# A change to a kernel

A Trainium2 kernel in raw Bass. Each change is traced through the code before it is run; then its result is given, and at the end why.

## The inputs

From the reference program:

~~~python
kernel_name = 'mk_decoder_postln_d4_seqx_r8_3918d8'
~~~

The reference program's inputs, by name, type and shape:

~~~text
x: float32 [8, 128, 256]
ctx_2048: float32 [8, 128, 256]
mask_BxS2_bk0: bool [8, 128]
L0_attn_w_qkv: float32 [3072, 256]
L0_attn_w_proj: float32 [256, 2048]
L0_xattn_Wq: float32 [512, 256]
L0_xattn_Wk: float32 [256, 64]
L0_xattn_Wv: float32 [256, 64]
L0_xattn_Wsk: float32 [256, 64]
L0_xattn_Wsv: float32 [256, 64]
L0_xattn_Wo: float32 [256, 256]
L0_ffn_weight: float32 [256, 256]
L0_ffn_lora_A: float32 [8, 16, 256]
L0_ffn_lora_B: float32 [8, 256, 16]
L0_ffn_router_w: float32 [8, 256]
L1_attn_Wq: float32 [256, 2048]
L1_attn_Wk: float32 [256, 2048]
L1_attn_Wv: float32 [256, 2048]
L1_attn_Wo: float32 [2048, 256]
L1_attn_lambda_init: float32 [16]
L1_xattn_gamma: float32 []
L1_ffn_gate_w: float32 [32, 256]
L1_ffn_Wg: float32 [32, 256, 96]
L1_ffn_Wu: float32 [32, 256, 96]
L1_ffn_Wd: float32 [32, 96, 256]
L1_ffn_cWg: float32 [16, 256, 128]
L1_ffn_cWu: float32 [16, 256, 128]
L1_ffn_cWd: float32 [16, 128, 256]
L2_attn_Wq: float32 [256, 256]
L2_attn_bq: float32 [256]
L2_attn_Wk: float32 [256, 256]
L2_attn_bk: float32 [256]
L2_attn_Wv: float32 [256, 256]
L2_attn_bv: float32 [256]
L2_attn_Wo: float32 [256, 256]
L2_attn_bo: float32 [256]
L2_xattn_w: float32 [256]
L2_xattn_u: float32 [256]
L2_ffn_Wg: float32 [16, 256]
L2_ffn_W1: float32 [16, 176, 256]
L2_ffn_W2: float32 [16, 256, 176]
L2_ffn_W3: float32 [16, 176, 256]
L2_ffn_W1s: float32 [352, 256]
L2_ffn_W2s: float32 [256, 352]
L2_ffn_W3s: float32 [352, 256]
L3_attn_in_proj_w: float32 [256, 1024]
L3_attn_conv_w: float32 [512, 1, 4]
L3_attn_conv_b: float32 [512]
L3_attn_x_proj_w: float32 [512, 160]
L3_attn_dt_proj_w: float32 [128, 512]
L3_attn_dt_proj_b: float32 [512]
L3_attn_out_proj_w: float32 [512, 256]
L3_attn_A_log: float32 [512, 16]
L3_attn_D_param: float32 [512]
L3_ffn_gate_w: float32 [8, 256]
L3_ffn_w1: float32 [8, 128, 256]
L3_ffn_w2: float32 [8, 256, 128]
L3_ffn_w3: float32 [8, 128, 256]
L3_ffn_sw1: float32 [128, 256]
L3_ffn_sw2: float32 [256, 128]
L3_ffn_sw3: float32 [128, 256]
~~~

## The kernel

This version passes the check below. Parts that the changes do not touch are left out, as marked.

~~~python
from collections import namedtuple
from contextlib import ExitStack
import numpy as np
import concourse.bass as bass
from concourse import mybir
F32 = mybir.dt.float32
F32R = mybir.dt.float32r
BF16 = mybir.dt.bfloat16
U16 = mybir.dt.uint16
I32 = mybir.dt.int32
U8 = mybir.dt.uint8
ALU = mybir.AluOpType
# ... lines 13 to 16 left out
CLAMP = 17.0
SLOTW = 4096
LAYERS = (0, 1, 2, 3, 4, 5, 6, 7, 8, 9, 10, 11)
SM = {}
SMN = 0
for _n, _w in (("r0", 16), ("r1", 64), ("r2", 32), ("r3", 16), ("lam", 16), ("gam", 1), ("bq", 2), ("bqr", 2), ("bk", 2),
               ("bkr", 2), ("bv", 256), ("bo", 256), ("w", 2), ("u", 2), ("cw", 16), ("cb", 4), ("db", 4), ("al", 64),
               ("dp", 4)):
    SM[_n] = (SMN, SMN + _w)
    SMN += _w
CF = {}
CFN = 0
for _n, _w in (("id", 128), ("bm16", 8), ("cos", 128), ("sin", 128), ("lowq", 1), ("lowk", 1)):
    CF[_n] = (CFN, CFN + _w)
    CFN += _w
CB = {}
CBN = 0
for _n, _w in (("idb", 128), ("m0", 512), ("mc", 512)):
    CB[_n] = (CBN, CBN + _w)
    CBN += _w
NSEL = 24 + 32 + 25
RF = {}
RFN = 0
for _n, _w in (("place", 1), ("row", 1), ("own", 1), ("order", 4), ("tag", 8), ("spare", 3), ("large", 32), ("small", 32), ("region", 32)):
    RF[_n] = (RFN, RFN + _w)
    RFN += _w
RB = {}
RBN = 0
for _n, _w in (("tri", 128), ("ones", 128), ("region", 32)):
    RB[_n] = (RBN, RBN + _w)
    RBN += _w
RF8 = {}
RF8N = 0
for _n, _w in (("place", 1), ("row", 1), ("own", 1), ("order", 4), ("spare", 2), ("large", 16), ("region", 16)):
    RF8[_n] = (RF8N, RF8N + _w)
    RF8N += _w
RB8 = {}
RB8N = 0
for _n, _w in (("tri", 128), ("ones", 128), ("region", 16)):
    RB8[_n] = (RB8N, RB8N + _w)
    RB8N += _w
TILES = 63
TILES8 = 47
# ... lines 60 to 65 stand in the diff
LW, SW = 640, 768
def bits(a):
    return (np.ascontiguousarray(a, np.float32).view(np.uint32) >> 16).astype(np.uint16)
def constants():
    p = np.arange(128)
    cf = np.zeros((128, CFN), np.float32)
    cf[:, CF["id"][0]:CF["id"][1]] = np.eye(128)
    cf[:, CF["bm16"][0]:CF["bm16"][1]] = 0.25 * (p[:, None] // 16 == np.arange(8)[None, :])
    d = p % 16
    j = (d % 8).astype(np.float32)
    theta = np.float32(10000.0) ** (np.float32(-2.0) * j / np.float32(16))
    ang = (np.arange(1, 129, dtype=np.float32)[None, :] * theta[:, None].astype(np.float32)).astype(np.float32)
    cf[:, CF["cos"][0]:CF["cos"][1]] = np.cos(ang)
    cf[:, CF["sin"][0]:CF["sin"][1]] = np.sin(ang) * np.where(d < 8, -1.0, 1.0)[:, None]
    cf[:, CF["lowq"][0]] = -1.0 * (p % 32 % 3 == 2)
    cf[:, CF["lowk"][0]] = -1.0 * (p % 32 % 3 == 1)
    cb = np.zeros((128, CBN), np.float32)
    cb[:, CB["idb"][0]:CB["idb"][1]] = np.eye(128)
    m0 = np.where(p[:, None] % 4 == p[None, :] % 4, 0.0, NEG)
    cb[:, CB["m0"][0]:CB["m0"][1]] = np.tile(m0, (1, 4))
    mc = np.where(p[:, None] >= p[None, :], 0.0, NEG)
    cb[:, CB["mc"][0]:CB["mc"][1]] = np.tile(mc, (1, 4))
    q = p % 32
    h4 = p // 32
    al = np.zeros((128, 8, 512), np.float32)
    slopes = np.power(np.float32(2.0), np.float32(-8.0) * np.arange(32, dtype=np.float32) / np.float32(32))
    for jb, segs in enumerate(WIN):
        for src, k0, n, col in segs:
            rel = (k0 + np.arange(n))[None, :] - (32 * jb + q)[:, None]
            ok = (rel <= 0) & (-rel < (64 if src else 32))
            for g in range(8):
                v = slopes[4 * g + h4][:, None].astype(np.float32) * rel.astype(np.float32)
                al[:, g, col:col + n] = np.where(ok, v, NEG)
    sel = np.zeros((128, NSEL, 128), np.float32)
    f = np.arange(128)
    for part in range(3):
        for i in range(24):
            sel[32 * part + (128 * i + f) // 96, i, f] = 1.0
        for i in range(32):
            sel[32 * part + i, 24 + i, f] = 1.0
        for i in range(25):
            sel[32 * part + np.minimum((128 * i + f) // 176, 16), 56 + i, f] = 1.0
    rf = np.zeros((128, RFN), np.float32)
# ... lines 109 to 146 left out
SHARED = {"read": "kept", "high": "chosen", "rowed": "counted", "scaled": "slots", "lam": "totals", "joined": "tabled",
          "gathered": "places", "oturned": "xupright", "ocopied": "xcopied", "worked": "prod", "gturned": "aturned",
          "gcopied": "acopied", "gwout": "ycopied", "softed": "dproj", "gath_a": "absexp", "gath_d": "onemore",
# ... lines 150 to 152 left out
          "sprod": "seen", "saturned": "spreadC", "sacopied": "summedup", "sdown": "logged", "sycopied": "xproj",
          "based": "squared", "spread4": "fed", "gathered4": "gatedout"}
# ... lines 155 to 157 left out
    def at(self, n):
        return self.sem, (self.base + n if n > 0 else 0)
# ... lines 160 to 162 left out
    def wait_ge(self, sem, value):
        if value > self.seen.get(sem, 0):
            self.seen[sem] = value
            self.e.wait_ge(sem, value)
# ... lines 167 to 187 left out
def build(nc, A, out):
    with ExitStack() as ctx:
# ... lines 190 to 195 left out
        Y = sb("Y", [128, 8, 256])
# ... lines 197 to 207 left out
        with nc.sbuf_tensor("WL", [128, 3 * SLOTW + 11312], F32) as WL:
            pass
        W = sb("W", [128, 3, SLOTW])
        AR0 = sb("AR0", [128, 11312])
# ... lines 212 to 232 left out
        def plain():
            return Room((AR0, 11312), (AR1, 12288))
# ... lines 235 to 287 left out
        def chunk(k):
            o = 640 if k == first_chunk[11] else 0
            return W[:, k % 3, o:o + sizes[k]]
# ... lines 291 to 378 left out
        def pe_turn(e, E, T, n=4):
# ... lines 380 to 382 left out
        class GroupedAttention:
            def __init__(self, l):
                self.l = l
                room = Room((AR0, 11312), (AR2[:, 2048:5120], 3072))
# ... lines 387 to 391 left out
                spare = Room(*[(W[:, i, 2560:4096], 1536) for i in range(3)])
# ... lines 393 to 656 left out
        class WindowAttention:
            PARTS = ((0, 0, 128), (0, 128, 512), (1, 0, 512))
            def __init__(self, l):
                self.l = l
                self.k0 = first_chunk[l]
                room = Room((AR0, 11312))
# ... lines 663 to 677 left out
                W0 = W[:, self.k0 % 3, :]
                W1 = W[:, (self.k0 + 1) % 3, :]
# ... lines 680 to 1136 left out
        class DifferenceAttention:
            SUMMED = 55
            def __init__(self, l):
                self.l = l
                room = Room((AR0, 11312), (AR2, 5120))
# ... lines 1142 to 1816 left out
        shares_sent, tables_sent = [16 * (TILES // 3 + (TILES8 + 2 - x) // 3) for x in range(3)], [0]
# ... lines 1818 to 1825 left out
        class Experts:
# ... lines 1827 to 1831 left out
            def __init__(self, l, units, free, turn, entries, scaled_in):
# ... lines 1833 to 1835 left out
                self.room = room = Room((AR0, 11312))
# ... lines 1837 to 2113 left out
        class DispatchedExperts:
            def __init__(self, l):
# ... lines 2116 to 2119 left out
                room = Room((CR[:, base + RBN:2 * 3584].bitcast(F32), (2 * 3584 - base - RBN) // 2),
                            (AR0[:, 10240:11312], 1072))
# ... lines 2122 to 2135 left out
                tiles = Room((AR0[:, 8192:10240], 2048))
# ... lines 2137 to 2140 left out
                self.G = [W[:, 2 * (b // 4), 1024 * (b % 4):1024 * (b % 4 + 1)] for b in range(8)]
                n = TILES
                self.T = stage(logits=8, kept=8, chosen=8, counted=8, ranked=8, slots=8, totals=1, tabled=1, lessmax=1, lexped=1,
                               shares=1, widened=1, startsup=1, owned=1, xupright=n, xcopied=n, gate=n, silued=n, prod=n,
                               aturned=n, acopied=n, down=n, ycopied=n, directed=n, spread4=16, gathered4=4)
# ... lines 2146 to 2168 left out
            def sp(self, e):
# ... lines 2170 to 2182 left out
                for b in range(8):
                    e.e.dma_start(self.G[b], zs[128 * TILES + 512 * b:128 * TILES + 512 * (b + 1), :].rearrange("(p j) n -> p (j n)", j=4)).then_inc(s_z[b], 16)
# ... lines 2185 to 2235 left out
            def pe_turn_a(self, e, i):
                T, a = self.T, self.a[i % 2]
                e.wait_ge(*T.prod.at(i + 1))
                e.wait_ge(*T.acopied.at(i))
# ... lines 2240 to 2242 left out
            def pe_down(self, e, i, at):
                T = self.T
                e.wait_ge(*T.acopied.at(i + 1))
                e.wait_ge(*T.ycopied.at(i))
# ... lines 2247 to 2274 left out
            def pe_gather(self, e, b):
                T, G = self.T, self.G[b].rearrange("p (j n) -> p j n", j=4)
# ... lines 2277 to 2279 left out
                for j in range(4):
                    t = e.mm(banks[b % 2][:, 0:256], self.D[b][j], G[:, j, :], j == 0, j == 3)
# ... lines 2282 to 2381 left out
            def dve_copy_a(self, e, i):
# ... lines 2383 to 2387 left out
                e.e.tensor_copy(self.aS[i % 2], o[:, 128:256]).then_inc(T.acopied.sem, 1)
# ... lines 2389 to 2410 left out
            def dve_combine(self, e, b):
                T, l, y, G = self.T, self.l, Y[:, b, :], self.G[b].rearrange("p (j n) -> p j n", j=4)
# ... lines 2413 to 2415 left out
                for j in range(4):
                    t = e.st3(y, G[:, j, :], self.share[:, b, j:j + 1], y if j else X[:, b, :], ALU.mult, ALU.add)
# ... lines 2418 to 2459 left out
            def act_copy_y(self, e, i):
# ... lines 2461 to 2464 left out
                e.e.copy(self.yg[i % 2], banks[5][:, 256 * (i % 2):256 * (i % 2 + 1)]).then_inc(T.ycopied.sem, 1)
# ... lines 2466 to 2490 left out
                    e.wait_ge(s_zero, 16 + 16 * 33)
                need_x(e, self.l, b)
                e.wait_ge(*T.slots.at(b + 1))
                for j in range(4):
                    e.e.indirect_dma_start(xs[:, :], bass.IndirectOffsetOnAxis(ap=self.rows[:, b, j:j + 1], axis=0),
                                           XX[:, b, :], None).then_inc(s_scat, 16)
            def pool_put(self, e, i):
                T = self.T
                e.wait_ge(*T.directed.at(i + 1))
                e.wait_ge(*T.ycopied.at(i + 1))
                e.e.indirect_dma_start(zs[:, :], bass.IndirectOffsetOnAxis(ap=self.dest[i % 3], axis=0), self.yg[i % 2],
                                       None).then_inc(s_put[i % 2], 16)
            def pool(self, e):
                self.pool_scatter(e, 7)
                for i in range(TILES):
                    self.pool_put(e, i)
                for b in range(4):
                    pool_rstd(e, self.l, b)
        class DispatchedSixteen:
            def __init__(self, l):
                self.l = l
                base = 2 * 4608 + 2 * RF8N
                self.rf = CR[:, 2 * 4608:base].bitcast(F32)
                self.rb = CR[:, base:base + RB8N]
                room = Room((AR1[:, 11264:12288], 1024))
                def blocks(n, dt=F32):
                    return room.take(8 * n, dt).rearrange("p (b e) -> p b e", b=8)
                self.share, self.rows = blocks(4), blocks(4).bitcast(I32)
                self.lg, self.mk, self.mS, self.ex = blocks(24), blocks(16, BF16), blocks(16), blocks(16)
                self.pad, self.cut, self.best = room.take(24), room.take(8), room.take(8)
                self.m, self.s = room.take(8), room.take(8)
                self.n, self.t, self.back, self.edge = room.take(16).bitcast(I32), room.take(16), room.take(16), room.take(17)
                self.below, self.hit = room.take(17), room.take(16)
                self.prod, self.offsets, self.tab = room.take(32), room.take(2), room.take(2).bitcast(I32)
                self.wide, self.own = room.take(128), room.take(TILES8)
                self.same, self.dest = room.ring(3, 4), [a.bitcast(I32) for a in room.ring(3, 1)]
                self.to = room.take(1)
                big = Room((AR1[:, 0:9408], 9408))
                self.S = big.take(2048).rearrange("p (b n) -> p b n", b=8)
                self.D = [big.ring(4, 128) for _ in range(8)]
                self.sg, self.a, self.aL, self.aR = big.ring(2, 176), big.ring(2, 176), big.ring(2, 128), big.ring(2, 128)
                self.shg, self.sha, self.shT = big.ring(2, 256), big.ring(2, 256), big.ring(2, 256)
                self.equal = big.take(512).rearrange("p (b j e) -> p b j e", b=8, j=4)
                rings = Room((Y[:, :, :].rearrange("p b n -> p (b n)"), 2048))
                self.xg, self.xt, self.yg = rings.ring(3, ROW), rings.ring(2, 256), rings.ring(2, 256)
                self.G = [(W[:, 0, :] if b < 4 else AR0)[:, 1024 * (b % 4):1024 * (b % 4 + 1)] for b in range(8)]
                n = TILES8
                self.T = stage(logits=8, visited=8, chosen=8, ranked=8, slots=8, totals=1, tabled=1, lessmax=1, lexped=1,
                               shares=1, widened=1, startsup=1, owned=1, xupright=n, xcopied=n, gate=n, silued=n, prod=n,
                               aturned=n, acopied=n, down=n, ycopied=n, directed=n, spread4=32, gathered4=8,
                               sgate=16, ssilued=16, sprod=16, saturned=16, sacopied=16, sdown=8, sycopied=8, based=8)
                self.router = smc("r2")
            def rfc(self, n):
                return self.rf[:, RF8[n][0]:RF8[n][1]]
            def rbc(self, n):
                return self.rb[:, RB8[n][0]:RB8[n][1]]
            def place(self, b):
                return banks[5][:, 272:288] if b < 4 else banks[2][:, 32:48] if b == 7 else banks[2][:, 0:16]
            def rank(self, b):
                return banks[5][:, 288:304] if b < 3 else banks[2][:, 48:64] if b == 7 else banks[2][:, 16:32]
            def ids(self, b):
                return XX[:, b, 256:260]
            def put(self, i):
                return s_put[i % 2], 16 * ((TILES + 1 - i % 2) // 2 + i // 2 + 1)
            def rows_in(self, i):
                return s_xg[i % 3], 16 * (TILES // 3 + i // 3 + 1)
            def sums_in(self, b):
                return s_z[b], (96 if b < 3 else 0) + 32
            def sp_front(self, e):
                e.wait_ge(*N[5].added.at(8))
                e.e.dma_start(self.rf, A["rf8"]).then_inc(s_rot, 16)
                e.e.dma_start(self.rb.bitcast(U16), A["rb8"]).then_inc(s_rot, 16)
                e.e.dma_start(CR[:, 5120:7168].bitcast(U16), A["sel"][:, 5120:7168]).then_inc(s_sel, 16)
                e.e.dma_start(WL[:, 0:SHARED8], A["ge"][:, 0:SHARED8]).then_inc(s_w8, 16)
                for o in range(SHARED8, 12288, 5056):
                    e.e.dma_start(WL[:, o:o + 5056], A["ge"][:, o:o + 5056]).then_inc(s_w8, 16)
                e.wait_ge(*layers[6].T.roped.at(8))
                e.e.dma_start(WL[:, 18944:20992], A["ge"][:, 18944:20992]).then_inc(s_large, 16)
            def sp_load(self, e, i):
                e.wait_ge(*self.T.xupright.at(i - 2))
                e.wait_ge(*self.T.directed.at(i - 2))
                at = nc.values_load(self.tab[i:i + 1, 1:2], engines=[mybir.EngineType.SP], min_val=0, max_val=32 * REGION,
                                    skip_runtime_bounds_check_because="a tile's rows lie in its expert's region")
                if i == 0:
                    e.wait_ge(s_scat, 16 * 64)
                e.e.dma_start(self.xg[i % 3], xs[bass.ds(at, 128), :]).then_inc(s_xg[i % 3], 16)
            def sp(self, e):
                e.wait_ge(*self.T.tabled.at(1))
                for i in range(TILES8):
                    self.sp_load(e, i)
                for i in (TILES8 - 2, TILES8 - 1):
                    e.wait_ge(*self.put(i))
                for b in range(8):
                    e.e.dma_start(self.G[b], zs[128 * TILES + 512 * b:128 * TILES + 512 * (b + 1), :].rearrange("(p j) n -> p (j n)", j=4)).then_inc(s_z[b], 16)
            def pe_visit(self, e, v):
                T = self.T
                e.wait_ge(s_rot, 16 * 9)
                if v >= 4:
                    e.wait_ge(*layers[6].T.exped.at(32))
                if v >= 5:
                    e.wait_ge(*T.visited.at(v))
                for b in (6, 7) if v == 7 else range(max(v - 1, 0), v):
                    e.wait_ge(*T.chosen.at(b + 1))
                    e.mm(self.rank(b), self.rbc("tri"), self.mk[:, b], True, False)
                    for x in range(b):
                        e.mm(self.rank(b), self.rbc("ones"), self.mk[:, x], False, False)
                    e.mm(self.rank(b), self.rbc("ones"), self.rbc("region"), False, True).then_inc(T.ranked.sem, 1)
                for b in (6, 7) if v == 6 else range(v, min(v + 1, 6)):
                    need_xt(e, self.l, b)
                    e.mm(self.place(b), XT[:, 0, tok(b)], self.router[:, 0:16], True, False)
                    e.mm(self.place(b), XT[:, 1, tok(b)], self.router[:, 16:32], False, True).then_inc(T.logits.sem, 1)
            def pe_totals(self, e):
                T = self.T
                e.wait_ge(*T.chosen.at(8))
                e.wait_ge(*N[7].added.at(8))
                for b in range(8):
                    t = e.mm(banks[0][:, 0:16], self.rbc("ones"), self.mk[:, b], b == 0, b == 7)
                t.then_inc(T.totals.sem, 1)
            def pe_starts(self, e):
                e.wait_ge(*self.T.widened.at(1))
                tp(e, banks[0][:, 256:256 + TILES8], self.wide[0:TILES8, :]).then_inc(self.T.startsup.sem, 1)
            def pe_shared_gate(self, e, t):
                T = self.T
                b, u = divmod(t, 2)
                e.wait_ge(s_w8, 48)
                need_xt(e, self.l, b)
                e.wait_ge(*layers[6].T.copied.at(32))
                e.wait_ge(*T.sprod.at(t - 1))
                k, o, n = (banks[4], 0, 512) if u == 0 else (banks[6][:, 0:192], 1024, 192)
                e.mm(k, XT[:, 0, tok(b)], WL[:, o:o + n], True, False)
                e.mm(k, XT[:, 1, tok(b)], WL[:, o + n:o + 2 * n], False, True).then_inc(T.sgate.sem, 1)
            def pe_shared_turn(self, e, t):
                T, a = self.T, self.sha[t % 2]
                e.wait_ge(*layers[6].T.divided.at(8))
                e.wait_ge(*T.visited.at(4))
                e.wait_ge(*T.sprod.at(t + 1))
                e.wait_ge(*T.sacopied.at(t))
                if t % 2 == 0:
                    tp(e, banks[5][:, 0:128], a[:, 0:128])
                    tp(e, banks[5][:, 128:256], a[:, 128:256]).then_inc(T.saturned.sem, 1)
                else:
                    tp(e, banks[5][0:96, 256:384], a[:, 0:96]).then_inc(T.saturned.sem, 1)
            def pe_shared_down(self, e, t):
                T, a = self.T, self.shT[t % 2]
                b, u = divmod(t, 2)
                e.wait_ge(*N[6].added.at(8))
                e.wait_ge(*T.sacopied.at(t + 1))
                e.wait_ge(*T.sycopied.at(b))
                o = banks[1][:, 256 * (b % 2):256 * (b % 2 + 1)]
                if u == 0:
                    e.mm(o, a[:, 0:128], WL[:, 1408:1664], True, False)
                    e.mm(o, a[:, 128:256], WL[:, 1664:1920], False, False)
                else:
                    e.mm(o, a[0:96, 0:128], WL[0:96, 1920:2176], False, True).then_inc(T.sdown.sem, 1)
            def pe_offset(self, i):
                return nc.values_load(self.tab[i:i + 1, 0:1], engines=[mybir.EngineType.PE], min_val=0,
                                      max_val=SHARED8 + 15 * EW, skip_runtime_bounds_check_because="offsets are made of an expert's number")
            def pe_turn_x(self, e, i):
                T = self.T
                e.wait_ge(*self.rows_in(i))
                e.wait_ge(*T.xcopied.at(i - 1))
                o = banks[6][:, 256 * (i % 2):256 * (i % 2 + 1)]
                tp(e, o[:, 0:128], self.xg[i % 3][:, 0:128])
                tp(e, o[:, 128:256], self.xg[i % 3][:, 128:256]).then_inc(T.xupright.sem, 1)
            def gates(self, i):
                return banks[2 + i % 2][:, 0:352].rearrange("p (t n) -> p t n", t=2)
            def pe_gate(self, e, i, at):
                T, x, o = self.T, self.xt[i % 2], banks[2 + i % 2][:, 0:352]
                e.wait_ge(*T.xcopied.at(i + 1))
                e.wait_ge(*T.prod.at(i - 1))
                e.mm(o, x[:, 0:128], WL[:, bass.ds(at, 352)], True, False)
                e.mm(o, x[:, 128:256], WL[:, bass.ds(at + 352, 352)], False, True).then_inc(T.gate.sem, 1)
            def pe_turn_a(self, e, i):
                T, a = self.T, self.a[i % 2]
                e.wait_ge(*T.prod.at(i + 1))
                e.wait_ge(*T.acopied.at(i))
                o = banks[4][:, 256 * (i % 2):256 * (i % 2 + 1)]
                tp(e, o[:, 0:128], a[:, 0:128])
                tp(e, o[0:48, 128:256], a[:, 128:176]).then_inc(T.aturned.sem, 1)
            def pe_down(self, e, i, at):
                T = self.T
                e.wait_ge(*T.acopied.at(i + 1))
                e.wait_ge(*T.ycopied.at(i))
                o = banks[5][:, 256 * (i % 2):256 * (i % 2 + 1)]
                e.mm(o, self.aL[i % 2], WL[:, bass.ds(at + 704, 256)], True, False)
                e.mm(o, self.aR[i % 2][0:48, :], WL[0:48, bass.ds(at + 960, 256)], False, True).then_inc(T.down.sem, 1)
            def pe_gather(self, e, b):
                T, G = self.T, self.G[b].rearrange("p (j n) -> p j n", j=4)
                e.wait_ge(*T.spread4.at(4 * b + 4))
                e.wait_ge(*self.sums_in(b))
                e.wait_ge(*N[self.l].added.at(b - 1))
                for j in range(4):
                    t = e.mm(banks[2 + b % 2][:, 0:256], self.D[b][j], G[:, j, :], j == 0, j == 3)
# ... lines 2684 to 2691 stand in the diff
                        self.pe_totals(e)
                    self.pe_shared_turn(e, t)
# ... lines 2694 to 2700 stand in the diff
                    if s == 8:
# ... lines 2702 to 2708 stand in the diff
                        self.pe_gate(e, s, at[s])
                    if s + 1 < TILES8:
                        at[s + 1] = self.pe_offset(s + 1)
# ... lines 2712 to 2717 stand in the diff
                    pe_turn_state(e, self.l, b)
            def dve_begin(self, e):
                e.e.memset(self.lg[:, :, 16:24], -BIG).then_inc(e.sem, e.up())
                e.e.memset(self.cut, -BIG).then_inc(e.sem, e.up())
                e.settle()
            def dve_visit(self, e, v):
                T = self.T
                if v < 7:
                    e.wait_ge(*T.logits.at(8 if v == 6 else v + 1))
                if v:
                    e.wait_ge(*T.ranked.at(8 if v == 7 else v))
                for b in (6, 7) if v == 7 else range(max(v - 1, 0), v):
                    t = e.tt(self.mS[:, b], self.rank(b), self.mk[:, b], ALU.mult)
                    if v < 7 or b == 6:
                        t.then_inc(e.sem, e.up())
                for b in (6, 7) if v == 6 else range(v, min(v + 1, 6)):
                    t = e.e.tensor_copy(self.lg[:, b, 0:16], self.place(b))
                    if v == 6 and b == 6:
                        t.then_inc(e.sem, e.up())
                t.then_inc(T.visited.sem, 1)
            def dve_choose(self, e, b):
                T = self.T
                e.wait_ge(*T.visited.at(min(b, 6) + 1))
                e.e.max(self.best, self.lg[:, b, 0:16]).then_inc(e.sem, e.up())
                e.settle()
                e.e.tensor_copy(self.cut[:, 0:4], self.best[:, 0:4]).then_inc(e.sem, e.up())
                e.settle()
                e.e.match_replace(self.pad, self.cut, self.lg[:, b], BIG).then_inc(e.sem, e.up())
                e.settle()
                e.ts(self.mk[:, b], self.pad[:, 0:16], BIG, ALU.is_equal).then_inc(T.chosen.sem, 1)
            def dve_slots(self, e, b):
                T = self.T
                e.wait_ge(*T.visited.at(min(b + 1, 7) + 1))
                e.settle()
                e.e.max(XX[:, b, 256:264], self.mS[:, b]).then_inc(T.slots.sem, 1)
            def dve_table(self, e):
                T = self.T
                e.e.memset(self.edge[:, 0:1], 0.0).then_inc(e.sem, e.up())
                e.wait_ge(*T.totals.at(1))
                e.ts(self.n, banks[0][:, 0:16], 127.0, ALU.add).then_inc(e.sem, e.up())
                e.settle()
                e.ts(self.n, self.n, 7, ALU.logical_shift_right).then_inc(e.sem, e.up())
# ... lines 2760 to 2777 left out
            def dve_own(self, e):
                e.wait_ge(*self.T.startsup.at(1))
                e.ts(self.own, banks[0][:, 256:256 + TILES8], self.rfc("own"), ALU.add).then_inc(self.T.owned.sem, 1)
# ... lines 2781 to 2798 left out
                         XX[:, :, 256:260].unsqueeze(3).broadcast_to([128, 8, 4, 16]), ALU.is_equal).then_inc(e.sem, e.up())
                elif part == 2:
                    e.settle()
                    e.tt(self.equal, self.equal, self.ex.unsqueeze(2).broadcast_to([128, 8, 4, 16]),
                         ALU.mult).then_inc(e.sem, e.up())
                else:
                    e.settle()
                    e.red(self.share, self.equal, ALU.add).then_inc(T.shares.sem, 1)
            def dve_shared_prod(self, e, t):
                T, g, a = self.T, self.shg[t % 2], self.sha[t % 2]
                e.wait_ge(*T.ssilued.at(t + 1))
                e.wait_ge(*T.saturned.at(t - 1))
                if t % 2 == 0:
                    e.tt(a, g, banks[4][:, 256:512], ALU.mult).then_inc(T.sprod.sem, 1)
                else:
                    e.tt(a[:, 0:96], g[:, 0:96], banks[6][:, 96:192], ALU.mult).then_inc(T.sprod.sem, 1)
            def dve_copy_a(self, e, i):
                T = self.T
                o = banks[4][:, 256 * (i % 2):256 * (i % 2 + 1)]
                e.wait_ge(*T.aturned.at(i + 1))
                e.wait_ge(*T.down.at(i - 1))
                e.e.tensor_copy(self.aL[i % 2], o[:, 0:128])
                e.e.tensor_copy(self.aR[i % 2][0:48, :], o[0:48, 128:256]).then_inc(T.acopied.sem, 1)
            def dve_prod(self, e, i):
                T, g, a, u = self.T, self.sg[i % 2], self.a[i % 2], self.gates(i)[:, 1]
                e.wait_ge(*T.silued.at(i + 1))
                e.wait_ge(*T.aturned.at(i - 1))
                e.tt(a, g, u, ALU.mult).then_inc(T.prod.sem, 1)
            def dve_same(self, e, i):
                e.wait_ge(*self.T.owned.at(1))
                e.wait_ge(*self.rows_in(i))
                e.ts(self.same[i % 3], self.xg[i % 3][:, 256:260], self.own[:, i:i + 1], ALU.is_equal).then_inc(e.sem, e.up())
            def dve_direct(self, e, i):
                e.settle()
                e.st3(self.same[i % 3], self.rfc("order"), self.xg[i % 3][:, 264:265], self.same[i % 3], ALU.add,
                      ALU.mult).then_inc(e.sem, e.up())
            def dve_dest(self, e, i):
                T = self.T
                e.settle()
                if i >= 3:
                    e.wait_ge(*self.put(i - 3))
                e.red(self.to, self.same[i % 3], ALU.max).then_inc(e.sem, e.up())
                e.settle()
# ... lines 2842 to 2851 stand in the diff
                        self.dve_slots(e, 7)
                    self.dve_shared_prod(e, t)
                    if t == SOON8:
                        self.dve_table(e)
                    if t == SOON8 + 1:
                        self.dve_less(e)
                self.dve_own(e)
                for s in range(TILES8 + 1):
                    if s < TILES8:
                        self.dve_same(e, s)
                    if s >= 1:
                        self.dve_copy_a(e, s - 1)
                    if s < TILES8:
                        self.dve_direct(e, s)
                        self.dve_prod(e, s)
                        self.dve_dest(e, s)
                    if 2 <= s < 6:
# ... lines 2869 to 2874 stand in the diff
                        dve_norm(e, self.l, b - 1)
                dve_norm(e, self.l, 3)
            def act_shared_silu(self, e, t):
                T = self.T
                e.wait_ge(*T.sgate.at(t + 1))
                e.wait_ge(*T.sprod.at(t - 1))
                if t % 2 == 0:
                    e.act(self.shg[0], banks[4][:, 0:256], ACT.Silu).then_inc(T.ssilued.sem, 1)
                else:
                    e.act(self.shg[1][:, 0:96], banks[6][:, 0:96], ACT.Silu).then_inc(T.ssilued.sem, 1)
            def act_shared_copy(self, e, t):
                T, o = self.T, self.shT[t % 2]
                e.wait_ge(*T.saturned.at(t + 1))
                e.wait_ge(*T.sdown.at((t - 1) // 2))
                if t % 2 == 0:
                    e.e.copy(o, banks[5][:, 0:256]).then_inc(T.sacopied.sem, 1)
                else:
                    e.e.copy(o[0:96, 0:128], banks[5][0:96, 256:384]).then_inc(T.sacopied.sem, 1)
            def act_shared_out(self, e, b):
                T = self.T
                e.wait_ge(*T.sdown.at(b + 1))
                e.e.copy(self.S[:, b, :], banks[1][:, 256 * (b % 2):256 * (b % 2 + 1)]).then_inc(T.sycopied.sem, 1)
            def act_copy_x(self, e, i):
                T = self.T
                e.wait_ge(*T.xupright.at(i + 1))
                e.wait_ge(*T.gate.at(i - 1))
                e.e.copy(self.xt[i % 2], banks[6][:, 256 * (i % 2):256 * (i % 2 + 1)]).then_inc(T.xcopied.sem, 1)
            def act_silu(self, e, i):
                T = self.T
                e.wait_ge(*T.gate.at(i + 1))
                e.wait_ge(*T.prod.at(i - 1))
                e.act(self.sg[i % 2], self.gates(i)[:, 0], ACT.Silu).then_inc(T.silued.sem, 1)
            def act_copy_y(self, e, i):
                T = self.T
                e.wait_ge(*T.down.at(i + 1))
                if i >= 2:
                    e.wait_ge(*self.put(i - 2))
                e.e.copy(self.yg[i % 2], banks[5][:, 256 * (i % 2):256 * (i % 2 + 1)]).then_inc(T.ycopied.sem, 1)
            def act_behind(self, e, t):
                if t < 16:
                    self.act_shared_silu(e, t)
                if t >= 1:
                    self.act_shared_copy(e, t - 1)
                if t >= 2 and t % 2 == 0:
# ... lines 2919 to 2926 stand in the diff
                self.act_copy_x(e, 0)
                pieces = [(o, min(o + 1024, 18944)) for o in range(12288, 18944, 1024)] + [(20992, SHARED8 + 16 * EW)]
                for s in range(TILES8 + 1):
                    if s < TILES8:
                        self.act_silu(e, s)
                    if s + 1 < TILES8:
                        self.act_copy_x(e, s + 1)
                    if s < 8:
                        o, n = pieces[s]
                        e.e.dma_start(WL[:, o:n], A["ge"][:, o:n]).then_inc(s_late, 16)
                    if s >= 1:
                        self.act_copy_y(e, s - 1)
                    if 8 <= s < 40:
# ... lines 2940 to 2945 stand in the diff
                e.wait_ge(*self.T.slots.at(b + 1))
                e.ts(self.rows[:, b], self.ids(b), -1.0 - 32 * REGION, ALU.add).then_inc(e.sem, e.up())
            def pool_scatter(self, e, b, j):
                need_x(e, self.l, b)
                if j == 0:
                    self.pool_rows(e, b)
                    e.settle()
                e.e.indirect_dma_start(xs[:, :], bass.IndirectOffsetOnAxis(ap=self.rows[:, b, j:j + 1], axis=0),
                                       XX[:, b, :], None).then_inc(s_scat, 16)
            def pool_base(self, e, b):
                T = self.T
                e.wait_ge(*T.sycopied.at(b + 1))
                e.tt(self.S[:, b, :], self.S[:, b, :], X[:, b, :], ALU.add).then_inc(T.based.sem, 1)
            def pool_put(self, e, i):
                T = self.T
                e.wait_ge(*T.directed.at(i + 1))
                e.wait_ge(*T.ycopied.at(i + 1))
                e.e.indirect_dma_start(zs[:, :], bass.IndirectOffsetOnAxis(ap=self.dest[i % 3], axis=0), self.yg[i % 2],
                                       None).then_inc(s_put[i % 2], 16)
# ... lines 2965 to 2972 stand in the diff
            BEGUN = 1
            def __init__(self, l):
                super().__init__(l, [8, 5, 6, 7, 0, 1, 2, 3, 4], 1, 1, 9, True)
                self.R = Routing(l, self.room, 8, 2)
                self.clamped = self.room.take(64).rearrange("p (b e) -> p b e", b=8)
                self.router = smc("r3")
            @staticmethod
            def rows(u):
                return [(u, 0, 128)]
            def dve_route(self, e, j):
                T, R = self.T, self.R
                if j == 0:
                    R.dve_logits(e, T.logits)
                    e.ts(self.clamped, R.lg, CLAMP, ALU.min).then_inc(T.lessmax.sem, 1)
                    e.wait_ge(*T.lessmax.at(1))
                    R.dve_top(e, self.clamped)
                    e.wait_ge(*T.lexped.at(1))
                    e.ts(R.ex, R.ex, 1.0, ALU.add).then_inc(e.sem, e.up())
                    e.settle()
                    e.e.reciprocal(R.ex, R.ex).then_inc(e.sem, e.up())
                    e.e.memset(self.c3[:, :, 8:9], 1.0).then_inc(e.sem, e.up())
                    e.settle()
                    e.tt(self.c3[:, :, 0:8], R.ex, R.mk, ALU.mult).then_inc(T.shares.sem, 1)
            def act_route(self, e, j):
                T = self.T
                if j == 0:
                    e.wait_ge(*T.lessmax.at(1))
                    e.act(self.R.ex, self.R.lg, ACT.Exp, scale=-1.0).then_inc(T.lexped.sem, 1)
            def pool(self, e):
                e.wait_ge(*self.T.shares.at(1))
                self.pool_split(e, 2)
                super().pool(e)
        class RotaryAttention:
            def __init__(self, l, after):
                self.l, self.after = l, after
                room, early = after.room, after.early
                self.wq = [CR[:, 512 + 1024 * i:1536 + 1024 * i].bitcast(F32) for i in range(4)]
                self.wq += [CR[:, 7168 + 1024 * i:8192 + 1024 * i].bitcast(F32) for i in range(2)]
                self.ws = [w.rearrange("p (c n) -> p c n", c=2) for w in self.wq]
                self.tmp = early.ring(4, 512)
                self.q3 = early.take(2048).rearrange("p (c n) -> p c n", c=2)
                self.k3 = room.take(2048).rearrange("p (c n) -> p c n", c=2)
# ... lines 3015 to 3110 left out
            def pe_tail(self, e):
# ... lines 3112 to 3124 left out
                eight.pe_shared_gate(e, 0)
                eight.pe_shared_gate(e, 1)
# ... lines 3127 to 3129 left out
                eight.pe_shared_turn(e, 0)
                eight.pe_shared_down(e, 0)
                wkv.pe_turn_out(e, 7)
                eight.pe_shared_gate(e, 2)
                eight.pe_visit(e, 5)
                eight.pe_shared_turn(e, 1)
                pe_turn_state(e, l + 1, 6)
                eight.pe_shared_down(e, 1)
                eight.pe_shared_gate(e, 3)
                pe_turn_state(e, l + 1, 7)
                eight.pe_visit(e, 6)
                eight.pe_shared_turn(e, 2)
                eight.pe_shared_down(e, 2)
                eight.pe_shared_gate(e, 4)
                eight.pe_shared_turn(e, 3)
                eight.pe_shared_down(e, 3)
# ... lines 3146 to 3217 left out
            def dve_tail(self, e):
# ... lines 3219 to 3242 left out
                eight.dve_shared_prod(e, 0)
# ... lines 3244 to 3249 left out
                eight.dve_shared_prod(e, 1)
# ... lines 3251 to 3254 left out
                eight.dve_shared_prod(e, 2)
                eight.dve_shared_prod(e, 3)
# ... lines 3257 to 3289 left out
            def act_tail(self, e):
# ... lines 3291 to 3299 left out
                eight.act_behind(e, 0)
                act_copy_state(e, l + 1, 5)
                eight.act_behind(e, 1)
                act_copy_state(e, l + 1, 6)
                eight.act_behind(e, 2)
                act_copy_state(e, l + 1, 7)
                eight.act_behind(e, 3)
                eight.act_behind(e, 4)
# ... lines 3308 to 3384 left out
        class WeightedKeyValues:
            def __init__(self, l):
                self.l = l
                self.early = Room((AR0[:, 6656:11312], 4656))
                self.room = room = Room((AR0[:, 0:6656], 6656), (AR1, 12288))
# ... lines 3390 to 3509 left out
        class Mamba:
            def __init__(self, l):
                self.l = l
                early, room = Room((AR0[:, 6656:11312], 4656)), Room((AR0[:, 0:6656], 6656), (AR1, 12288))
# ... lines 3514 to 3521 left out
                g0, behind = early.take(2048), W[:, :, :].rearrange("p a n -> p (a n)")[:, 6272:8832]
# ... lines 3523 to 4155 left out
        at, place = 0, {}
# ... lines 4157 to 4231 left out
    I = {k: np.asarray(v) for k, v in inputs.items()}
# ... lines 4233 to 4330 left out
~~~

## The check

Each version is built for the chip and then run in the instruction-level simulator with its race detector on. The run must end, and the outputs must be finite and agree with the reference within bounds. A version can fail by a data race, a semaphore race, a deadlock, NaN or inf, wrong values, a read of memory that it has not written, or a refusal by the build. The simulator fills memory that was never written with NaN and refuses most reads of bytes that still belong to an earlier tile. The race detector takes semaphore waits and drains, with what follows from them, as order. Queue order serves between TensorE's matmuls and transposes, except in the row-tile case below; on another engine it does not order a compute instruction's write after an earlier compute instruction's read, whatever the distance. It also counts as data races, when nothing orders them, two engines on one PSUM bank and 32-partition quadrant, reads included; two matmuls from different row tiles of one tiling mode into one bank and quadrant; and two Pool instructions in which different Q7 cores both read or both write the same 16 partitions, the cores being counted from each operand's start partition. A wait on an engine's compute instruction covers its earlier compute instructions. Most reads of SBUF or PSUM bytes last written under another tensor's name are refused, padding included.

## Change 1, to the kernel above

~~~diff
--- before.py
+++ after.py
@@ -60,6 +60,7 @@
 EW = 1216
 SHARED8 = 2176
 SOON8 = 4
+FRONT8 = 12
 LATE = 19
 REGION = 1024
 ROW = 265
@@ -2684,8 +2685,8 @@
                 t.then_inc(T.gathered4.sem, 1)
             def pe(self, e):
                 T = self.T
-                for t in range(SOON8, 16):
-                    if t + 1 < 16:
+                for t in range(SOON8, FRONT8):
+                    if t + 1 < FRONT8:
                         self.pe_shared_gate(e, t + 1)
                     if t == SOON8:
                         self.pe_visit(e, 7)
@@ -2694,7 +2695,7 @@
                     self.pe_shared_down(e, t)
                 e.wait_ge(*T.tabled.at(1))
                 self.pe_starts(e)
-                e.wait_ge(*T.sprod.at(16))
+                e.wait_ge(*T.sprod.at(FRONT8))
                 at = {0: self.pe_offset(0)}
                 self.pe_turn_x(e, 0)
                 for s in range(TILES8 + 1):
@@ -2702,7 +2703,7 @@
                         e.wait_ge(s_late, 32 + 16 * 16)
                         e.wait_ge(s_large, 16 + 64 + 16)
                     if s == 1:
-                        e.wait_ge(*T.sacopied.at(16))
+                        e.wait_ge(*T.sacopied.at(FRONT8))
                     if s >= 1:
                         self.pe_turn_a(e, s - 1)
                     if s < TILES8:
@@ -2712,6 +2713,14 @@
                         self.pe_turn_x(e, s + 1)
                     if s >= 1:
                         self.pe_down(e, s - 1, at.pop(s - 1))
+                e.wait_ge(*T.acopied.at(TILES8))
+                self.pe_shared_gate(e, FRONT8)
+                e.wait_ge(*T.ycopied.at(TILES8))
+                for t in range(FRONT8, 16):
+                    if t + 1 < 16:
+                        self.pe_shared_gate(e, t + 1)
+                    self.pe_shared_turn(e, t)
+                    self.pe_shared_down(e, t)
                 for b in range(4):
                     self.pe_gather(e, b)
                 for b in range(4):
@@ -2842,10 +2851,10 @@
                 e.ts(self.dest[i % 3], self.rfc("place"), 128.0 * i, ALU.add, self.to, ALU.max).then_inc(T.directed.sem, 1)
             def dve_sum(self, e, b):
                 e.wait_ge(*self.T.gathered4.at(b + 1))
-                e.wait_ge(*self.T.based.at(8))
+                e.wait_ge(*self.T.based.at(b + 1))
                 dve_add(e, self.l, b, banks[2 + b % 2][:, 0:256], base=self.S[:, b, :])
             def dve(self, e):
-                for t in range(SOON8, 16):
+                for t in range(SOON8, FRONT8):
                     if t == SOON8:
                         self.dve_visit(e, 7)
                         self.dve_slots(e, 6)
@@ -2869,6 +2878,8 @@
                         self.dve_shares(e, s - 2)
                     if s == 20:
                         layers[10].dve_mask(e)
+                for t in range(FRONT8, 16):
+                    self.dve_shared_prod(e, t)
                 for b in range(4):
                     self.dve_sum(e, b)
                     if b:
@@ -2919,8 +2930,10 @@
                     self.act_shared_out(e, t // 2 - 1)
             def act(self, e):
                 T, l = self.T, self.l
-                for t in range(SOON8 + 1, 17):
+                for t in range(SOON8 + 1, FRONT8):
                     self.act_behind(e, t)
+                self.act_shared_copy(e, FRONT8 - 1)
+                self.act_shared_out(e, FRONT8 // 2 - 1)
                 e.wait_ge(*T.lessmax.at(1))
                 e.act(self.ex, self.ex, ACT.Exp).then_inc(T.lexped.sem, 1)
                 e.wait_ge(*N[7].added.at(8))
@@ -2940,6 +2953,9 @@
                         b, j = divmod(s - 8, 4)
                         e.wait_ge(*T.shares.at(1))
                         e.act(self.D[b][j], ident, ACT.Identity, scale=self.share[:, b, j:j + 1]).then_inc(T.spread4.sem, 1)
+                self.act_shared_silu(e, FRONT8)
+                for t in range(FRONT8 + 1, 17):
+                    self.act_behind(e, t)
                 for b in range(4):
                     act_copy_state(e, l, b)
             def pool_rows(self, e, b):
@@ -2965,8 +2981,10 @@
             def pool(self, e):
                 for i in range(TILES8):
                     self.pool_put(e, i)
-                    if 4 <= i < 12:
+                    if 4 <= i < 4 + FRONT8 // 2:
                         self.pool_base(e, i - 4)
+                for b in range(FRONT8 // 2, 8):
+                    self.pool_base(e, b)
                 for b in range(4):
                     pool_rstd(e, self.l, b)
         class SharedAndTwoExperts(Experts):
~~~

### Trace

1. Hunks in order.
- `FRONT8 = 12` is added beside `SOON8 = 4`.
- `pe`: the shared loop runs t = 4..11, gate lookahead stops at 11, and the waits become `sprod.at(12)` and `sacopied.at(12)`.
- `pe` after the tile loop: waits on `acopied.at(47)` and `ycopied.at(47)`, with shared gates, turns and downs for t = 12..15. It touches banks 4, 6, 5, 1 and the weights `WL[:, 0:2176]`.
- `dve_sum`: `based.at(8)` becomes `based.at(b + 1)`.
- `dve`: shared products 12..15 move behind the tile loop.
- `act`: behind-steps 5..11, then copy 11 and out 5; silu 12 and steps 13..16 come after the tiles.
- `pool`: bases 0..5 inside the puts, bases 6 and 7 after them.

2. Does the ACT split keep every step once? `act_behind(t)` does silu t, copy t-1, and out t//2-1 for even t. Steps 5..11 give silu 5..11 and copies 4..10, with outs 2, 3, 4 at t = 6, 8, 10. The two added lines give copy 11 and out 5. Later come silu 12, then t = 13 (silu 13, copy 12), t = 14 (silu 14, copy 13, out 6), t = 15 (silu 15, copy 14), and t = 16 (copy 15, out 7). All of them occur once.

3. Can the front half deadlock? At t = 11 PE skips gate 12, does turn 11 after `sprod.at(12)`, then down 11 after `sacopied.at(12)`, which copy 11 provides. Copy 11 needs `saturned.at(12)` from turn 11 and `sdown.at(5)` from down 9. DVE does products 4..11, so `sprod` reaches 12. `pe_starts` needs the table and own chain; `dve_table` at t = 4 and `dve_less` at t = 5 still lie below 12. No cycle is found here.

4. Can the back half deadlock? Gate 12 needs `sprod.at(11)`, already met. Silu 12 on ACT comes after the last `act_copy_y`, which needs `put(44)` and `down.at(47)`; both precede gate 12 in progress. Product 12 on DVE comes after `dve_copy_a(46)`. Gate 13 (t = 12) needs `sprod.at(12)`. Turn 12 needs `sprod.at(13)` and `sacopied.at(12)`. Down 12 needs `sacopied.at(13)`, given by copy 12 in `act_behind(13)`, whose silu 13 needs gate 13, already issued. Gate 14 needs `sprod.at(13)`. Last, turn 15 needs product 15, whose silu needs gate 15, issued at t = 14. Down 15 needs copy 15, from step 16. The chain ends.

5. PSUM between tiles and the second shared part.
- Bank 4: gate 12 writes `banks[4]` 0:512. Its tile readers are the `dve_copy_a` copies, and `acopied.at(47)` covers the last two.
- Bank 6: gate 13 follows `xcopied`, already observed through `pe_gate(46)`.
- Bank 5: turn 12 follows `ycopied.at(47)`, so ACT's last read is done.
- Bank 1: downs follow `sycopied.at(b)`.
- At the front, `pe_turn_x` in bank 6 follows `sprod.at(12)`, and `pe_down(0)` in bank 5 follows `sacopied.at(12)`.

These places are ordered by semaphores.

6. `dve_sum(b)` now waits for base b only. It reads `S[:, b]`, which `pool_base(b)` writes. Sums here are b = 0..3, with bases given in the put loop at i = 4..7. Same-block ordering is intact; the users of S in later layers are left out.

7. What becomes of the shared weights until t = 15? `pe_shared_gate` reads `WL[:, 0:1024]` for u = 0 and `WL[:, 1024:1408]` for u = 1. `pe_shared_down` reads 1408:1920 and 1920:2176. In the old order all of these finished before the tiles, since PE waited for `sprod.at(16)` and `sacopied.at(16)` and issued the downs earlier than the tiles' downs. Now t = 12..15 read them after the last tile.

Which later writers touch WL 0:2176? `W = sb("W", [128, 3, SLOTW])` takes the place of WL's first 12288 columns, with `AR0` following (their sizes sum to WL's). `self.G = [(W[:, 0, :] if b < 4 else AR0)[:, 1024 * (b % 4):...]` puts G[0] over 0:1024, G[1] over 1024:2048 and G[2] over 2048:3072. So the three gather buffers sit on the shared expert's weights.

8. What holds their DMA back? `sp` is printed whole: the loop of `sp_load`, then `for i in (TILES8 - 2, TILES8 - 1): e.wait_ge(*self.put(i))`, then eight `dma_start(self.G[b], ...)`. It has no wait on `sgate`, `sdown` or `sprod`.

Follow put(46) back: `pool_put(46)` waits for `ycopied.at(47)`, which follows ACT's copy after `down.at(47)`, incremented by the second matmul of `pe_down(46)`. In PE's stream, `pe_shared_gate(12)` comes after that matmul, so the increment covers none of the shared reads of t = 12..15. `xupright` and `directed` in `sp_load` are older still.

Does anything run the other way, making the puts wait for the shared tail? Pool's bases 6 and 7 come after the last put; put 46 does not depend on them. So nothing orders them.

9. Do the accesses meet in practice? After `ycopied.at(47)` there is one indirect DMA; the Trainium skill's DMA page gives about 2 µs fixed cost per transfer. Then SP starts G[0]. Meanwhile PE goes through four dependent gate, silu, product, turn, copy, down rounds. Gate 12 reads `WL[:, 0:1024]` shortly before G[0]'s write of the same bytes, with no semaphore between them. Gate 14 reads the same columns later, possibly after the write, and downs 12..15 read 1408:2176 against G[1] and G[2]. A late read could also be refused for a foreign tensor's name, or use zs rows as weights, but the unordered pair of gate 12 and G[0] exists on every schedule.

10. Remaining places. `sp_front`'s `s_w8` count is three increments (one plus o = 2176 and 7232), so 48 is unchanged. The `pieces` loaded by ACT start at column 12288 and do not touch the shared weights. XT of blocks 6 and 7 is read late, yet `act_copy_state` for blocks 0..3 stands behind step 16.

11. Weighing: splits, counts and banks close. The moved reads of `WL[:, 0:2176]` collide with the G loads that SP releases on the puts alone. That pair is unordered on every schedule and is first met when G[0] is written after gate 12's read. A refused read of W's bytes through WL is the second possibility, and wrong values the third. The forecast is a data race in SBUF.

Verdict before the run: it fails with a data race (chance of passing: 4 in 100).

### Result

The version failed with a data race.

~~~text
RaceCondition: Single-core race (core 0)
WRITE(W) without proper synchronization with prior op READ(WL) which is PE instruction #5557, but this WRITE is only synchronized with PE instructions through #5556. The current op is SDMA packets on HWDGE queue of SP (qSPDynamicHW) engines 0,1,2,3,4,5,6,7,8,9,10,11,12,13,14,15 (#228 on engine 0).
Prior Instruction I-12255 :  PE Matmult out=[dt.float32@ps4_set:[[512, 128], [1, 512]]] in=[dt.float32@WL_set:[[23600, 128], [1, 512]], dt.float32@XT_set+768:[[2048, 128], [1, 128]]] start_tensor_calc=True stop_tensor_calc=False tile_size=(128, 128) tile_position=(0, 0) 
Current Instruction I-1297 :  SP DMACopy wait:S[s_put0]>=896 out=[dt.float32@W_set:[[12288, 128], [1, 1024]]] in=[dt.float32@zs_set+2064384:[[1024, 128], [1, 1024]]] queue=qSPDynamicHW mode=Copy oob_is_err=True cce_op=AluOpType.bypass single_packet=False ant_dge_precooked=True  update:S[s_b0]+=16
~~~

## Trying a fix

Steps 7 and 8 found it: #5557 is gate 12's first matmul reading `WL[:, 0:512]`, and I-1297 is the `G[0]` load behind `s_put0`. `G[1]` and `G[2]` share the fault. `sycopied.at(8)` before the loads follows all downs and keeps gathers behind ACT's last bank 1 read.

~~~diff
--- before.py
+++ after.py
@@ -2582,4 +2582,5 @@
                 for i in (TILES8 - 2, TILES8 - 1):
                     e.wait_ge(*self.put(i))
+                e.wait_ge(*self.T.sycopied.at(8))
                 for b in range(8):
                     e.e.dma_start(self.G[b], zs[128 * TILES + 512 * b:128 * TILES + 512 * (b + 1), :].rearrange("(p j) n -> p (j n)", j=4)).then_inc(s_z[b], 16)
~~~

Copy-out 7 waits for `sdown.at(8)`, whose matmul stands behind every late gate and down in PE's stream, so all three overlapping loads become ordered. The shared tail needs none of the G loads, so no cycle arises. Remaining risk lies in left-out code that leaned on the old `based.at(8)`, or reuse of the shared buffers or semaphores by a later layer. That risk is moderate, and a pass is more likely than not. Chance of passing: 77 in 100.

The patched version passed the check.

The pass confirms that the added order closes the reported race; nothing was run on a chip. It is a cure with more order than needed: `G[0]` to `G[2]` overlap the shared weights, yet all eight loads wait, and `sdown.at(8)` would cover the reads. Lost is the overlap of `G[3]` to `G[7]` with the shared tail. Nothing printed shows that the gathers must follow ACT's bank 1 read; this layer's gathers write banks 2 and 3.

## Why change 1 failed

The rule is that a semaphore wait, made on the issuing sequencer before the DMA is dispatched (the Trainium skill's DMA page), orders the DMA only after the PE instructions that the awaited count covers, directly or through a chain of waits. Before the change all shared matmuls preceded the tiles' downs in PE's stream, so the last put covered them. A chip could be harmed too: the skill's architecture page calls unsynced concurrent access to the same memory a real hazard.

The trace in hindsight. Steps 7 and 8 decided it, and they hold: one supplied the overlap, the other followed the last put back along PE's stream. The result bears out the pair that step 9 put first. The refused read and the wrong values that step 11 ranks lower were not tested apart; the patched version removes this cause of both, since no G load can start before `sycopied.at(8)`, which follows `sdown.at(8)`. Step 6 stopped at left-out lines for the later users of `S`.

To carry over. When compute reads are moved later on one engine, find every later write of those bytes, by a DMA, by another engine or, on an engine other than TensorE, by a compute instruction of the same engine, and under another tensor name too, and check that some wait or explicit drain ahead of it covers the moved reads, directly or through a chain of waits.
